# A change to a kernel

A Trainium2 kernel in Tile for eight cores. Each change is traced through the code before it is run; then its result is given, and at the end why.

## The inputs

From the reference program:

~~~python
kernel_name = 'mk_adj_resnorm_d2_adj_512_ea45e1'
~~~

The reference program's inputs, by name, type and shape, before any split over the cores:

~~~text
x: bfloat16 [3327, 512]
adj: bfloat16 [3327, 3327]
L0_gnn_W: bfloat16 [4, 512, 128]
L0_gnn_b: bfloat16 [4, 128]
L0_gnn_a_self: bfloat16 [4, 128]
L0_gnn_a_neigh: bfloat16 [4, 128]
L1_gnn_W_sa: bfloat16 [512, 512]
L1_gnn_a_sa: bfloat16 [1, 1024]
L1_gnn_W_gcnb: bfloat16 [512, 512]
L1_gnn_b_gcnb: bfloat16 [512]
L1_gnn_Wa: bfloat16 [1, 1024]
L1_gnn_ba: bfloat16 [1]
L1_gnn_Wb: bfloat16 [1, 1024]
L1_gnn_bb: bfloat16 [1]
~~~

## The kernel

This version passes the check below.

~~~python
from concourse import mybir
import concourse.bass as bass
from concourse.expressions import smin
from concourse.masks import make_identity
BF = mybir.dt.bfloat16
F32 = mybir.dt.float32
ALU = mybir.AluOpType
AF = mybir.ActivationFunctionType
ET = mybir.EngineType
GROUPS = [list(range(8))]
D = 512
H = 4
NR = 416
NJ = [128, 128, 128, 32]
OFF = [0, 128, 288, 256]
POOL_SLOTS = {0, 2, 4, 6, 9, 12, 14, 17, 19, 22}
def ti(s):
    return 3 * (s % 8) + s // 8 if s < 24 else s
def input_shard_spec():
    return {}
def kernel(tc, ins, outs):
    nc = tc.nc
    with tc.manual_schedule(engines={ET.PE, ET.Activation, ET.DVE, ET.Pool, ET.SP}):
        body(tc, nc, ins, outs[0])
def body(tc, nc, ins, out):
    x, adj = ins["x"], ins["adj"]
    pid = nc.partition_id()
    q0 = pid * 128
    ra = pid * 16 + 3072
    rb = smin(pid * 16 + 3200, 3311)
    ctx = []
    def open_pool(**k):
        p = tc.tile_pool(**k)
        ctx.append(p)
        return p.__enter__()
    cst = open_pool(name="cst", bufs=1)
    pp = open_pool(name="psum", bufs=8, space=bass.MemoryType.PSUM)
    work = open_pool(name="work", bufs=2)
    ppool = open_pool(name="ppool", bufs=10)
    def bank(dt=F32):
        return pp.tile([128, 512 if dt == F32 else 1024], dt, name="bank", tag="bank")
    W0 = cst.tile([128, H, 4, 128], BF, name="W0")
    nc.scalar.dma_start(out=W0[:], in_=ins["L0_gnn_W"][:, :, :].rearrange("h (p c) o -> p h c o", c=4))
    sm = cst.tile([8, 128], BF, name="sm")
    brow = cst.tile([1, 2, D], BF, name="brow")
    Xo = cst.tile([128, 4, D], BF, name="Xo")
    nc.vector.memset(Xo[:, 3, :], 0.0)
    xm = x[0:3072, :].rearrange("(j q) f -> q j f", j=3)
    am = adj[0:3072, :].rearrange("(j q) f -> q j f", j=3)
    nc.sync.dma_start(out=sm[0:4, :], in_=ins["L0_gnn_a_self"][:, :])
    nc.scalar.dma_start(out=sm[4:8, :], in_=ins["L0_gnn_a_neigh"][:, :])
    nc.sync.dma_start(out=Xo[:, 0:3, :], in_=xm[bass.ds(q0, 128), :, :])
    nc.sync.dma_start(out=Xo[0:16, 3, :], in_=x[bass.ds(ra, 16), :])
    nc.sync.dma_start(out=Xo[16:32, 3, :], in_=x[bass.ds(rb, 16), :])
    Ac = [cst.tile([128, 3, 1024 if cc < 3 else 256], BF, name=f"Ac{cc}", tag=f"big{cc}") for cc in range(4)]
    A3 = cst.tile([128, 3328], BF, name="A3")
    nc.vector.memset(A3[:], 0.0)
    def load_a(eng, cc):
        lo, w = 1024 * cc, (1024 if cc < 3 else 255)
        eng.dma_start(out=Ac[cc][:, :, 0:w], in_=am[bass.ds(q0, 128), :, lo:lo + w])
    load_a(nc.sync, 0)
    nc.sync.dma_start(out=A3[0:16, 0:3327], in_=adj[bass.ds(ra, 16), :])
    nc.sync.dma_start(out=A3[16:32, 0:3327], in_=adj[bass.ds(rb, 16), :])
    nc.scalar.dma_start(out=brow[:, 0, :], in_=ins["L0_gnn_b"][:, :].rearrange("(a h) o -> a (h o)", a=1))
    ident = cst.tile([128, 128], BF, name="ident")
    make_identity(nc, ident[:])
    ones = cst.tile([128, 128], BF, name="ones")
    nc.vector.memset(ones[:], 1.0)
    warm = cst.tile([128, D], BF, name="warm")
    nc.vector.memset(warm[:], 0.0)
    bw = bank()
    def filler(k, n=512):
        for _ in range(k):
            nc.tensor.matmul(bw[:, 0:n], lhsT=warm[:, 0:128], rhs=warm[:, 0:n], start=True, stop=True)
    filler(12)
    mhalf = cst.tile([128, 1], F32, name="mhalf")
    nc.vector.memset(mhalf[:], -0.5)
    town = cst.tile([128, 4, H], F32, name="town")
    nc.vector.memset(town[:], 0.0)
    sown = cst.tile([128, 4, H], F32, name="sown")
    nc.vector.memset(sown[:], 0.0)
    A25 = cst.tile([128, 4, 128], BF, name="A25")
    nc.gpsimd.memset(A25[:], 0.0)
    def arow(s, j):
        if s == 25:
            return A25[:, j, :]
        if j == 3:
            return A3[:, 128 * s:128 * s + 128]
        return Ac[s // 8][:, j, 128 * (s % 8):128 * (s % 8) + 128]
    aT = cst.tile([128, 8], BF, name="aT")
    b = bank(BF)
    nc.tensor.transpose(b[:, 0:8], sm[:], ident[:8, :8])
    nc.vector.tensor_copy(aT[:], b[:, 0:8])
    def wT(src, dst, engs):
        for h2 in range(2):
            b = bank(BF)
            for hi in range(2):
                for c in range(4):
                    nc.tensor.transpose(b[:, 512 * hi + 128 * c:512 * hi + 128 * c + 128], src(c, 2 * h2 + hi), ident[:])
            dv = dst[:, 2 * h2:2 * h2 + 2, :].rearrange("p a b -> p (a b)")
            if engs[h2] == 0:
                nc.vector.tensor_copy(dv, b[:])
            else:
                nc.scalar.copy(dv, b[:])
    W0T = cst.tile([128, 4, D], BF, name="W0T", tag="WT")
    wT(lambda c, h: W0[:, h, c, :], W0T, (0, 1))
    XT = cst.tile([128, 4, NR], BF, name="XT", tag="XT")
    for c2 in range(2):
        b = bank(BF)
        bv = b[:].rearrange("p (c n) -> p c n", c=2)
        for ci in range(2):
            for j in range(4):
                nc.tensor.transpose(bv[:, ci, OFF[j]:OFF[j] + NJ[j]], Xo[:, j, (2 * c2 + ci):D:4], ident[:, :NJ[j]])
        if c2 == 0:
            nc.vector.tensor_copy(XT[:, 0:2, :], bv[:, :, 0:NR])
        else:
            nc.scalar.copy(XT[:, 2:4, :], bv[:, :, 0:NR])
    filler(2, 384)
    b = bank()
    Wa = cst.tile([128, 4, 8], BF, name="Wa")
    bv = b[:, 0:32].rearrange("p (c k) -> p c k", c=4)
    for h in range(H):
        for c in range(4):
            nc.tensor.matmul(bv[:, c, h:8:4], lhsT=W0T[:, h, 128 * c:128 * c + 128], rhs=aT[:, h:8:4], start=True, stop=True)
    nc.vector.tensor_copy(Wa[:], bv)
    tall = cst.tile([128, 26, H], F32, name="tall")
    FA = [cst.tile([128, 8 if j < 3 else 2, 516], BF, name=f"FA{j}", tag=f"fa{j}") for j in range(4)]
    AT = cst.tile([128, 26, NR], BF, name="AT")
    abank = {}
    def build_mm(s0):
        b = bank(BF)
        bv = b[:].rearrange("p (c n) -> p c n", c=2)
        for si in range(2):
            for j in range(4):
                nc.tensor.transpose(bv[:, si, OFF[j]:OFF[j] + NJ[j]], arow(s0 + si, j), ident[:, :NJ[j]])
        abank[s0] = bv
    def build_ev(s0, eng):
        if eng == 0:
            nc.vector.tensor_copy(AT[:, s0:s0 + 2, :], abank[s0][:, :, 0:NR])
        else:
            nc.scalar.copy(AT[:, s0:s0 + 2, :], abank[s0][:, :, 0:NR])
    filler(2, 384)
    with tc.collective(replica_groups=GROUPS, shared_outs=[tall[:]] + [f[:] for f in FA], sems=5) as cc:
        sem = cc.sems
        b = bank()
        for j in range(4):
            for c in range(4):
                nc.tensor.matmul(b[:NJ[j], 8 * j:8 * j + 8], lhsT=XT[:, c, OFF[j]:OFF[j] + NJ[j]], rhs=Wa[:, c, :],
                                 start=c == 0, stop=c == 3)
        nc.vector.tensor_copy(town[:, 0:3, :], b[:, 0:24].rearrange("p (j h) -> p j h", h=8)[:, :, 4:8])
        nc.vector.tensor_copy(town[0:32, 3, :], b[0:32, 28:32])
        nc.vector.memset(Ac[1][0:1, 0, 0:2], 0.0)
        inc = cc.remote_dma_broadcast_einops(
            tall[:, 0:24, :].rearrange("p (r j) h -> p r (j h)", j=3), town[:, 0:3, :].rearrange("p j h -> p (j h)"),
            remote_sem=sem[0], repeat="R p f -> S p R f")
        inc += cc.remote_dma_broadcast_einops(tall[:, 24, :], town[0:16, 3, :], remote_sem=sem[0], repeat="R p f -> S (R p) f")
        inc += cc.remote_dma_broadcast_einops(tall[:, 25, :], town[16:32, 3, :], remote_sem=sem[0], repeat="R p f -> S (R p) f")
        nc.vector.tensor_copy(sown[:, 0:3, :], b[:, 0:24].rearrange("p (j h) -> p j h", h=8)[:, :, 0:4])
        nc.vector.tensor_copy(sown[0:32, 3, :], b[0:32, 24:28])
        wown = cst.tile([128, 4, H], F32, name="wown")
        nc.scalar.activation(wown[:], town[:], AF.Exp)
        u = cst.tile([128, H, NR], BF, name="u", tag="u")
        sB = cst.tile([128, NR], F32, name="sB", tag="sB")
        def own_s(h):
            b = bank()
            for c in range(4):
                nc.tensor.matmul(b[:, 0:NR], lhsT=Wa[:, c, h:h + 1].to_broadcast([128, 128]), rhs=XT[:, c, :], start=c == 0, stop=c == 3)
            if h < 3:
                nc.scalar.activation(u[:, h, :], b[:, 0:NR], AF.Exp, scale=0.8)
            else:
                nc.vector.tensor_copy(sB[:], b[:, 0:NR])
        finc = {}
        fbank = {}
        def feats_mm(j):
            n = NJ[j]
            b = bank()
            for c in range(4):
                nc.tensor.matmul(b[:n, :], lhsT=XT[:, c, OFF[j]:OFF[j] + n], rhs=W0[:, :, c, :], start=c == 0, stop=False)
            nc.tensor.matmul(b[:n, :], lhsT=ones[0:1, 0:n], rhs=brow[:, 0, :], start=False, stop=True)
            fbank[j] = b
        def feats(j):
            n = NJ[j]
            b = fbank[j]
            f = cst.tile([128, H, 129], BF, name=f"fo{j}", tag=f"fo{j}")
            nc.vector.tensor_tensor(f[:n, :, 0:128], b[:n, :].rearrange("p (h o) -> p h o", h=H),
                                    wown[:n, j, :].unsqueeze(2).to_broadcast([n, H, 128]), ALU.mult)
            nc.vector.tensor_copy(f[:n, :, 128:129], wown[:n, j, :].unsqueeze(2))
            fs = f[:].rearrange("p h o -> p (h o)")
            if j < 3:
                finc[j] = cc.remote_dma_broadcast_einops(FA[j][:], fs, remote_sem=sem[1 + j], repeat="R p f -> S p R f")
            else:
                i0 = cc.remote_dma_broadcast_einops(FA[3][:, 0, :], fs[0:16], remote_sem=sem[4], repeat="R p f -> S (R p) f")
                i0 += cc.remote_dma_broadcast_einops(FA[3][:, 1, :], fs[16:32], remote_sem=sem[4], repeat="R p f -> S (R p) f")
                finc[3] = i0
        own_s(0)
        build_mm(0)
        build_ev(0, 0)
        own_s(1)
        own_s(2)
        own_s(3)
        load_a(nc.sync, 1)
        load_a(nc.sync, 2)
        load_a(nc.sync, 3)
        build_mm(2)
        build_ev(2, 0)
        feats_mm(0)
        build_mm(4)
        feats_mm(1)
        build_mm(6)
        feats_mm(2)
        feats_mm(3)
        cc.wait_inc(sem[0], inc, acquire=[tall[:]])
        nt8 = cst.tile([128, 26, H], F32, name="nt8")
        nc.vector.tensor_scalar(nt8[:], tall[:], -0.8, None, ALU.mult)
        v = cst.tile([128, 26, H], F32, name="v")
        nc.scalar.activation(v[:], nt8[:], AF.Exp)
        feats(0)
        build_ev(4, 1)
        build_ev(6, 1)
        nc.gpsimd.tensor_copy(A25[:, 0:3, 0:112], Ac[3][:, :, 128:240])
        nc.gpsimd.tensor_copy(A25[:, 0:3, 113:128], Ac[3][:, :, 240:255])
        nc.gpsimd.tensor_copy(A25[0:32, 3, 0:112], A3[0:32, 3200:3312])
        nc.gpsimd.tensor_copy(A25[0:32, 3, 113:128], A3[0:32, 3312:3327])
        acc = [bank() for _ in range(4)]
        accR = bank()
        def aslice(jn, h):
            q = 4 * jn + h
            return acc[q // 3], 129 * (q % 3)
        pend = []
        done = [0, 0]
        def flush():
            for (P, f) in pend:
                for h in range(H):
                    nc.tensor.matmul(accR[32 * h:32 * h + 32, 0:129], lhsT=P[:, h, OFF[3]:OFF[3] + 32], rhs=f[:, 129 * h:129 * h + 129],
                                     start=done[1] == 0, stop=done[1] == 25, tile_position=(0, 32 * h), skip_group_check=True)
                done[1] += 1
            pend.clear()
        def mm(s, P):
            f = FA[s // 8][:, s % 8, :]
            for jn in range(3):
                for h in range(H):
                    a, o = aslice(jn, h)
                    nc.tensor.matmul(a[:, o:o + 129], lhsT=P[:, h, OFF[jn]:OFF[jn] + 128], rhs=f[:, 129 * h:129 * h + 129],
                                     start=(done[0] == 0 and o == 0), stop=done[0] == 25, skip_group_check=True)
            done[0] += 1
            pend.append((P, f))
            if done[0] % 5 == 0 or done[0] == 26:
                flush()
        Ps, Pts, rrs = {}, {}, {}
        due = []
        WsT = cst.tile([128, 4, D], BF, name="WsT", tag="WT")
        aT1 = cst.tile([128, 24], BF, name="aT1")
        V = cst.tile([128, 4, 2], BF, name="V")
        def act_r(i):
            rrs[i] = work.tile([128, NR], F32, name="rr", bufs=3)
            nc.scalar.activation(rrs[i][:], sB[:], AF.Relu, bias=tall[:, ti(i), 3:4])
        def mask(i):
            P = ppool.tile([128, H, NR], BF, name="P", tag="P")
            eng = nc.gpsimd if i in POOL_SLOTS else nc.vector
            eng.tensor_tensor(P[:], Pts.pop(i)[:], AT[:, i, :].unsqueeze(1).to_broadcast([128, H, NR]), ALU.mult)
            Ps[i] = P
            due.append((i + (4 if i in POOL_SLOTS else 1), i))
            due.sort()
        def step(i):
            if i % 2 == 0 and i + 8 < 26:
                build_mm(i + 8)
            Pts[i] = work.tile([128, H, NR], BF, name="Pt", tag="Pt", bufs=4)
            if i + 1 < 26:
                act_r(i + 1)
            nc.scalar.activation(Pts[i][:, 3, :], rrs.pop(i)[:], AF.Exp, scale=0.8, bias=nt8[:, ti(i), 3:4])
            if i % 2 == 1 and i + 7 < 26:
                build_ev(i + 7, 1)
            for h in range(3):
                nc.vector.tensor_scalar(Pts[i][:, h, :], u[:, h, :], v[:, ti(i), h:h + 1], None, ALU.max)
            if i > 0:
                mask(i - 1)
            if i in (1, 2, 3):
                feats(i)
            for _ in range(2):
                if i >= 5 and due and due[0][0] <= i - 1:
                    s_ = due.pop(0)[1]
                    mm(s_, Ps.pop(s_))
            if i == 14:
                b = bank(BF)
                nc.tensor.transpose(b[:, 0:24], sm1[:], ident[:24, :24])
                nc.scalar.copy(aT1[:], b[:, 0:24])
                wT(lambda c, o: Wsa[:, c, 128 * o:128 * o + 128], WsT, (1, 1))
            if i == 19:
                b = bank()
                bv = b[:, 0:8].rearrange("p (c k) -> p c k", c=4)
                for c in range(4):
                    for oc in range(4):
                        nc.tensor.matmul(bv[:, c, :], lhsT=WsT[:, oc, 128 * c:128 * c + 128], rhs=aT1[:, oc:8:4], start=oc == 0, stop=oc == 3)
                nc.scalar.copy(V[:], bv)
        act_r(0)
        for i in range(4):
            step(i)
        for j in range(4):
            cc.wait_inc(sem[1 + j], finc[j], acquire=[FA[j][:]])
    Wsa = cst.tile([128, 4, D], BF, name="Wsa")
    nc.vector.memset(Wsa[0:1, 0, 0:2], 0.0)
    nc.sync.dma_start(out=Wsa[:], in_=ins["L1_gnn_W_sa"][:, :].rearrange("(c p) f -> p c f", p=128))
    Wg = cst.tile([128, 4, D], BF, name="Wg")
    nc.sync.dma_start(out=Wg[:], in_=ins["L1_gnn_W_gcnb"][:, :].rearrange("(c p) f -> p c f", p=128))
    sm1 = cst.tile([24, 128], BF, name="sm1")
    nc.sync.dma_start(out=sm1[0:8, :], in_=ins["L1_gnn_a_sa"][:, :].rearrange("a (c p) -> (a c) p", p=128))
    nc.sync.dma_start(out=sm1[8:16, :], in_=ins["L1_gnn_Wa"][:, :].rearrange("a (c p) -> (a c) p", p=128))
    nc.sync.dma_start(out=sm1[16:24, :], in_=ins["L1_gnn_Wb"][:, :].rearrange("a (c p) -> (a c) p", p=128))
    nc.sync.dma_start(out=brow[:, 1, :], in_=ins["L1_gnn_b_gcnb"][:].rearrange("(a f) -> a f", a=1))
    bab = cst.tile([1, 2], BF, name="bab")
    nc.sync.dma_start(out=bab[:, 0:1], in_=ins["L1_gnn_ba"][:].rearrange("(a f) -> a f", a=1))
    nc.sync.dma_start(out=bab[:, 1:2], in_=ins["L1_gnn_bb"][:].rearrange("(a f) -> a f", a=1))
    for i in range(4, 26):
        step(i)
    mask(25)
    for _, s in due:
        mm(s, Ps.pop(s))
    def ln_a(y, n, eps):
        st = work.tile([128, 6], F32, name="st")
        nc.vector.bn_stats(st[:n, :], y)
        return st, y, n, eps
    def ln_b(q):
        st, y, n, eps = q
        mv = work.tile([128, 2], F32, name="mv", bufs=3)
        nc.vector.bn_aggr(mv[:n, :], st[:n, :])
        ve = work.tile([128, 1], F32, name="ve")
        nc.vector.tensor_scalar(ve[:n, :], mv[:n, 1:2], eps, None, ALU.add)
        rstd = work.tile([128, 1], F32, name="rstd", bufs=3)
        nc.gpsimd.tensor_tensor(rstd[:n, :], ve[:n, :], mhalf[:n, :], ALU.pow)
        return y, n, mv, rstd
    def ln_c(q, dst):
        y, n, mv, rstd = q
        nc.vector.tensor_scalar(dst, y, mv[:n, 0:1], rstd[:n, :], ALU.subtract, ALU.mult)
    def layernorm(y, n, dst, eps):
        ln_c(ln_b(ln_a(y, n, eps)), dst)
    at = cst.tile([128, 4, D], BF, name="at")
    def norm(j):
        rz = work.tile([128, H], F32, name="rz", bufs=4)
        if j < 3:
            for h in range(H):
                a, o = aslice(j, h)
                nc.vector.reciprocal(rz[:, h:h + 1], a[:, o + 128:o + 129])
            for h in range(H):
                a, o = aslice(j, h)
                nc.scalar.activation(at[:, j, 128 * h:128 * h + 128], a[:, o:o + 128], AF.Relu, scale=rz[:, h:h + 1])
        else:
            nc.vector.reciprocal(rz[:, 0:1], accR[:, 128:129])
            for h in range(H):
                nc.scalar.activation(at[0:32, 3, 128 * h:128 * h + 128], accR[32 * h:32 * h + 32, 0:128], AF.Relu,
                                     scale=rz[32 * h:32 * h + 32, 0:1])
    x1 = cst.tile([128, 4, D], BF, name="x1")
    nc.gpsimd.memset(x1[:, 3, :], 0.0)
    x1T = cst.tile([128, 4, NR], BF, name="x1T", tag="XT")
    XA = [cst.tile([128, 8 if j < 3 else 2, D], BF, name=f"XA{j}", tag=f"big{j}") for j in range(4)]
    sro = cst.tile([128, 4], F32, name="sro")
    nc.gpsimd.memset(sro[:], 0.0)
    sra = cst.tile([128, 26], F32, name="sra")
    with tc.collective(replica_groups=GROUPS, shared_outs=[sra[:]] + [t[:] for t in XA], sems=5) as cc:
        sem = cc.sems
        xinc = {}
        def send_x(j):
            if j < 3:
                xinc[j] = cc.remote_dma_broadcast_einops(XA[j][:], x1[:, j, :], remote_sem=sem[1 + j], repeat="R p f -> S p R f")
            else:
                i0 = cc.remote_dma_broadcast_einops(XA[3][:, 0, :], x1[0:16, 3, :], remote_sem=sem[4], repeat="R p f -> S (R p) f")
                i0 += cc.remote_dma_broadcast_einops(XA[3][:, 1, :], x1[16:32, 3, :], remote_sem=sem[4], repeat="R p f -> S (R p) f")
                xinc[3] = i0
        bsr = bank()
        ys = {}
        def y_bn(j):
            n = NJ[j]
            y = work.tile([128, D], BF, name="y", bufs=3)
            nc.vector.tensor_tensor(y[:n, :], at[:n, j, :], Xo[:n, j, :], ALU.add)
            ys[j] = ln_a(y[:n, :], n, 1e-5)
        def x_fin(j):
            n = NJ[j]
            ln_c(ys.pop(j), x1[:n, j, :])
            if j < 2:
                send_x(j)
        def x_t(j):
            n = NJ[j]
            b = bank(BF)
            bv = b[:, 0:512].rearrange("p (c n) -> p c n", c=4)
            for c in range(4):
                nc.tensor.transpose(bv[:, c, 0:n], x1[:, j, 128 * c:128 * c + 128], ident[:, :n])
            nc.scalar.copy(x1T[:, :, OFF[j]:OFF[j] + n], bv[:, :, 0:n])
            for c in range(4):
                nc.tensor.matmul(bsr[:n, j:j + 1], lhsT=x1T[:, c, OFF[j]:OFF[j] + n], rhs=V[:, c, 1:2], start=c == 0, stop=c == 3)
        norm(0)
        norm(1)
        y_bn(0)
        ys[0] = ln_b(ys[0])
        norm(2)
        y_bn(1)
        x_fin(0)
        ys[1] = ln_b(ys[1])
        norm(3)
        x_t(0)
        y_bn(2)
        x_fin(1)
        ys[2] = ln_b(ys[2])
        x_t(1)
        y_bn(3)
        x_fin(2)
        ys[3] = ln_b(ys[3])
        x_t(2)
        x_fin(3)
        x_t(3)
        nc.vector.tensor_copy(sro[:, 0:3], bsr[:, 0:3])
        nc.vector.tensor_copy(sro[0:32, 3:4], bsr[0:32, 3:4])
        inc = cc.remote_dma_broadcast_einops(sra[:, 0:24].rearrange("p (r j) -> p r j", j=3), sro[:, 0:3], remote_sem=sem[0], repeat="R p f -> S p R f")
        inc += cc.remote_dma_broadcast_einops(sra[:, 24:25], sro[0:16, 3:4], remote_sem=sem[0], repeat="R p f -> S (R p) f")
        inc += cc.remote_dma_broadcast_einops(sra[:, 25:26], sro[16:32, 3:4], remote_sem=sem[0], repeat="R p f -> S (R p) f")
        send_x(2)
        send_x(3)
        cc.wait_inc(sem[0], inc, acquire=[sra[:]])
        for j in range(4):
            cc.wait_inc(sem[1 + j], xinc[j], acquire=[XA[j][:]])
    slB = cst.tile([128, NR], F32, name="slB", tag="sB")
    b = bank()
    for c in range(4):
        nc.tensor.matmul(b[:, 0:NR], lhsT=V[:, c, 0:1].to_broadcast([128, 128]), rhs=x1T[:, c, :], start=c == 0, stop=c == 3)
    nc.scalar.copy(slB[:], b[:, 0:NR])
    x1d = cst.tile([128, 4, D], BF, name="x1d")
    nc.vector.tensor_scalar(x1d[:, 0:3, :], x1[:, 0:3, :], 2.0, None, ALU.mult)
    nc.vector.tensor_scalar(x1d[0:32, 3, :], x1[0:32, 3, :], 2.0, None, ALU.mult)
    esum = cst.tile([128, NR], F32, name="esum")
    nc.gpsimd.memset(esum[:], 0.0)
    nsr = cst.tile([128, 2, 26], F32, name="nsr")
    nc.vector.tensor_scalar(nsr[:, 0, :], sra[:], -1.0, None, ALU.mult)
    nc.vector.tensor_scalar(nsr[:, 1, :], sra[:], -0.01, None, ALU.mult)
    CH = ((0, 288, (0, 1, 3)), (288, NR, (2,)))
    es = []
    def egroup(g):
        s0, ns = 4 * g, min(4, 26 - 4 * g)
        Eq = ppool.tile([128, H, NR], BF, name="Eq", tag="P")
        E1 = work.tile([128, H, NR], BF, name="E1", tag="Pt", bufs=4)
        E2 = work.tile([128, H, NR], BF, name="E2", tag="Pt", bufs=4)
        for k in range(ns):
            s = s0 + k
            nc.scalar.activation(E1[:, k, :], slB[:], AF.Exp, scale=-1.0, bias=nsr[:, 0, ti(s):ti(s) + 1])
            nc.scalar.activation(E2[:, k, :], slB[:], AF.Exp, scale=-0.01, bias=nsr[:, 1, ti(s):ti(s) + 1])
        nc.vector.tensor_tensor(E1[:, 0:ns, :], E1[:, 0:ns, :], E2[:, 0:ns, :], ALU.min)
        nc.vector.tensor_tensor(Eq[:, 0:ns, :], E1[:, 0:ns, :], AT[:, s0:s0 + ns, :], ALU.mult)
        for k in range(ns):
            nc.gpsimd.tensor_tensor(esum[:], esum[:], Eq[:, k, :], ALU.add)
            es.append(Eq[:, k, :])
    def xcol(s, c):
        return XA[s // 8][:, s % 8, 128 * c:128 * c + 128]
    tsT = cst.tile([128, 4, NR], BF, name="tsT", tag="u")
    uT = cst.tile([128, 4, NR], BF, name="uT")
    ab = cst.tile([128, 4, 2], F32, name="ab")
    gb = cst.tile([128, 4, D], BF, name="gb")
    rden = cst.tile([128, 4], F32, name="rden")
    ox = [None] * 4
    def gates(j):
        n = NJ[j]
        ns = slice(OFF[j], OFF[j] + n)
        b = bank()
        for c in range(4):
            nc.tensor.matmul(b[:n, 0:2], lhsT=tsT[:, c, ns], rhs=aT1[:, 8 + c:24:8], start=c == 0, stop=False)
        for c in range(4):
            nc.tensor.matmul(b[:n, 0:2], lhsT=x1T[:, c, ns], rhs=aT1[:, 12 + c:24:8], start=False, stop=False)
        nc.tensor.matmul(b[:n, 0:2], lhsT=ones[0:1, 0:n], rhs=bab[:], start=False, stop=True)
        nc.scalar.activation(ab[:n, j, :], b[:n, 0:2], AF.Tanh, scale=0.5)
        nc.vector.tensor_scalar(ab[:n, j, :], ab[:n, j, :], 0.5, 0.5, ALU.mult, ALU.add)
        g = bank()
        for c in range(4):
            nc.tensor.matmul(g[:n, :], lhsT=tsT[:, c, ns], rhs=Wg[:, c, :], start=c == 0, stop=False)
        nc.tensor.matmul(g[:n, :], lhsT=ones[0:1, 0:n], rhs=brow[:, 1, :], start=False, stop=True)
        nc.scalar.activation(gb[:n, j, :], g[:n, :], AF.Copy, scale=ab[:n, j, 1:2])
    def den(j):
        n = NJ[j]
        b = bank()
        nc.tensor.matmul(b[:n, 0:1], lhsT=esb[:, OFF[j]:OFF[j] + n], rhs=ones[:, 0:1], start=True, stop=True)
        nc.vector.tensor_scalar(rden[:n, j:j + 1], b[:n, 0:1], 1e-5, None, ALU.add)
        nc.vector.reciprocal(rden[:n, j:j + 1], rden[:n, j:j + 1])
        nc.vector.tensor_tensor(rden[:n, j:j + 1], rden[:n, j:j + 1], ab[:n, j, 0:1], ALU.mult)
    def out_rows(j):
        n = NJ[j]
        hh = bank()
        for c in range(4):
            nc.tensor.matmul(hh[:n, :], lhsT=uT[:, c, OFF[j]:OFF[j] + n], rhs=Wsa[:, c, :], start=c == 0, stop=c == 3)
        z = work.tile([128, D], F32, name="z")
        nc.vector.scalar_tensor_tensor(z[:n, :], hh[:n, :], rden[:n, j:j + 1], gb[:n, j, :], ALU.mult, ALU.add)
        sg = work.tile([128, D], BF, name="sg")
        nc.scalar.activation(sg[:n, :], z[:n, :], AF.Tanh, scale=0.5)
        y = work.tile([128, D], BF, name="y", bufs=3)
        nc.vector.tensor_tensor(y[:n, :], sg[:n, :], x1d[:n, j, :], ALU.add)
        o = cst.tile([128, D], BF, name=f"ox{j}", tag=f"fo{j}")
        layernorm(y[:n, :], n, o[:n, :], 4e-5)
        ox[j] = o
    def agg(lo, hi, rhs, slots, accs):
        for s in slots:
            for c in range(4):
                nc.tensor.matmul(accs[c][:, 0:hi - lo], lhsT=xcol(s, c), rhs=rhs(s)[:, lo:hi], start=s == 0, stop=s == 25)
    def evac(dst, lo, hi, accs, engs):
        for c in range(4):
            if engs[c] == 0:
                nc.vector.tensor_copy(dst[:, c, lo:hi], accs[c][:, 0:hi - lo])
            else:
                nc.scalar.copy(dst[:, c, lo:hi], accs[c][:, 0:hi - lo])
    at_rhs = lambda s: AT[:, s, :]
    e_rhs = lambda s: es[s]
    accT = [bank() for _ in range(4)]
    agg(0, 288, at_rhs, range(26), accT)
    for g in range(4):
        egroup(g)
    evac(tsT, 0, 288, accT, (0, 0, 0, 0))
    for g in range(4, 7):
        egroup(g)
    esb = cst.tile([128, NR], BF, name="esb")
    nc.gpsimd.tensor_copy(esb[:], esum[:])
    accE = [bank() for _ in range(4)]
    agg(0, 288, e_rhs, range(26), accE)
    evac(uT, 0, 288, accE, (0, 1, 0, 1))
    for j in (0, 1, 3):
        gates(j)
    for j in range(4):
        if j != 2:
            den(j)
    OA = [cst.tile([128, 8 if j < 3 else 2, D], BF, name=f"OA{j}", tag=f"fa{j}") for j in range(4)]
    om = out[0:3072, :].rearrange("(j r p) f -> j p r f", r=8, j=3, p=128)
    with tc.collective(replica_groups=GROUPS, shared_outs=[t[:] for t in OA], sems=4) as cc:
        sem = cc.sems
        def send_o(j):
            o = ox[j]
            if j < 3:
                i0 = cc.remote_dma_broadcast_einops(OA[j][:], o[:], remote_sem=sem[j], repeat="R p f -> S p R f")
            else:
                i0 = cc.remote_dma_broadcast_einops(OA[3][:, 0, :], o[0:16], remote_sem=sem[3], repeat="R p f -> S (R p) f")
                i0 += cc.remote_dma_broadcast_einops(OA[3][:, 1, :], o[16:32], remote_sem=sem[3], repeat="R p f -> S (R p) f")
            return i0
        oinc = {}
        for j in (0, 1, 3):
            out_rows(j)
            oinc[j] = send_o(j)
        for j in (0, 1, 3):
            cc.wait_inc(sem[j], oinc[j], acquire=[OA[j][:]])
        nc.sync.dma_start(out=om[0], in_=OA[0][:])
        nc.sync.dma_start(out=om[1], in_=OA[1][:])
        nc.sync.dma_start(out=out[3072:3200, :], in_=OA[3][:, 0, :])
        nc.sync.dma_start(out=out[3200:3312, :], in_=OA[3][0:112, 1, :])
        nc.sync.dma_start(out=out[3312:3327, :], in_=OA[3][113:128, 1, :])
        accT = [bank() for _ in range(4)]
        agg(288, NR, at_rhs, range(26), accT)
        evac(tsT, 288, NR, accT, (0, 1, 0, 1))
        accE = [bank() for _ in range(4)]
        agg(288, NR, e_rhs, range(12), accE)
        gates(2)
        den(2)
        agg(288, NR, e_rhs, range(12, 26), accE)
        evac(uT, 288, NR, accE, (0, 1, 0, 1))
        out_rows(2)
        oinc[2] = send_o(2)
        cc.wait_inc(sem[2], oinc[2], acquire=[OA[2][:]])
    nc.sync.dma_start(out=om[2], in_=OA[2][:])
    for p in reversed(ctx):
        p.__exit__(None, None, None)
~~~

## The check

Each version is built for the chip and then run in the instruction-level simulator with its race detector on. The run must end, and the outputs must be finite and agree with the reference within bounds. A version can fail by a data race, a semaphore race, a deadlock, NaN or inf, wrong values, a read of memory that it has not written, or a refusal by the build. The simulator fills memory that was never written with NaN and refuses most reads of bytes that still belong to an earlier tile. Tile gives a tile its slot at its first write; tiles of one tag take their slots in the order in which the code first writes them, while other ready work may be reordered; a deadlock over slots is found when the kernel is built.

## Change 1, to the kernel above

~~~diff
--- before.py
+++ after.py
@@ -39,12 +39,16 @@
     ppool = open_pool(name="ppool", bufs=10)
     def bank(dt=F32):
         return pp.tile([128, 512 if dt == F32 else 1024], dt, name="bank", tag="bank")
+    warm = cst.tile([128, D], BF, name="warm")
+    nc.vector.memset(warm[:], 0.0)
+    A3 = cst.tile([128, 3328], BF, name="A3")
+    nc.vector.memset(A3[:], 0.0)
     W0 = cst.tile([128, H, 4, 128], BF, name="W0")
     nc.scalar.dma_start(out=W0[:], in_=ins["L0_gnn_W"][:, :, :].rearrange("h (p c) o -> p h c o", c=4))
     sm = cst.tile([8, 128], BF, name="sm")
     brow = cst.tile([1, 2, D], BF, name="brow")
     Xo = cst.tile([128, 4, D], BF, name="Xo")
-    nc.vector.memset(Xo[:, 3, :], 0.0)
+    nc.gpsimd.memset(Xo[:, 3, :], 0.0)
     xm = x[0:3072, :].rearrange("(j q) f -> q j f", j=3)
     am = adj[0:3072, :].rearrange("(j q) f -> q j f", j=3)
     nc.sync.dma_start(out=sm[0:4, :], in_=ins["L0_gnn_a_self"][:, :])
@@ -53,8 +57,6 @@
     nc.sync.dma_start(out=Xo[0:16, 3, :], in_=x[bass.ds(ra, 16), :])
     nc.sync.dma_start(out=Xo[16:32, 3, :], in_=x[bass.ds(rb, 16), :])
     Ac = [cst.tile([128, 3, 1024 if cc < 3 else 256], BF, name=f"Ac{cc}", tag=f"big{cc}") for cc in range(4)]
-    A3 = cst.tile([128, 3328], BF, name="A3")
-    nc.vector.memset(A3[:], 0.0)
     def load_a(eng, cc):
         lo, w = 1024 * cc, (1024 if cc < 3 else 255)
         eng.dma_start(out=Ac[cc][:, :, 0:w], in_=am[bass.ds(q0, 128), :, lo:lo + w])
@@ -66,8 +68,6 @@
     make_identity(nc, ident[:])
     ones = cst.tile([128, 128], BF, name="ones")
     nc.vector.memset(ones[:], 1.0)
-    warm = cst.tile([128, D], BF, name="warm")
-    nc.vector.memset(warm[:], 0.0)
     bw = bank()
     def filler(k, n=512):
         for _ in range(k):
@@ -192,17 +192,14 @@
                 i0 = cc.remote_dma_broadcast_einops(FA[3][:, 0, :], fs[0:16], remote_sem=sem[4], repeat="R p f -> S (R p) f")
                 i0 += cc.remote_dma_broadcast_einops(FA[3][:, 1, :], fs[16:32], remote_sem=sem[4], repeat="R p f -> S (R p) f")
                 finc[3] = i0
+        own_s(3)
         own_s(0)
         build_mm(0)
         build_ev(0, 0)
         own_s(1)
         own_s(2)
-        own_s(3)
         load_a(nc.sync, 1)
-        load_a(nc.sync, 2)
-        load_a(nc.sync, 3)
         build_mm(2)
-        build_ev(2, 0)
         feats_mm(0)
         build_mm(4)
         feats_mm(1)
@@ -214,9 +211,6 @@
         nc.vector.tensor_scalar(nt8[:], tall[:], -0.8, None, ALU.mult)
         v = cst.tile([128, 26, H], F32, name="v")
         nc.scalar.activation(v[:], nt8[:], AF.Exp)
-        feats(0)
-        build_ev(4, 1)
-        build_ev(6, 1)
         nc.gpsimd.tensor_copy(A25[:, 0:3, 0:112], Ac[3][:, :, 128:240])
         nc.gpsimd.tensor_copy(A25[:, 0:3, 113:128], Ac[3][:, :, 240:255])
         nc.gpsimd.tensor_copy(A25[0:32, 3, 0:112], A3[0:32, 3200:3312])
@@ -244,7 +238,7 @@
                                      start=(done[0] == 0 and o == 0), stop=done[0] == 25, skip_group_check=True)
             done[0] += 1
             pend.append((P, f))
-            if done[0] % 5 == 0 or done[0] == 26:
+            if done[0] in (5, 10, 15, 20, 24, 26):
                 flush()
         Ps, Pts, rrs = {}, {}, {}
         due = []
@@ -280,21 +274,22 @@
                 if i >= 5 and due and due[0][0] <= i - 1:
                     s_ = due.pop(0)[1]
                     mm(s_, Ps.pop(s_))
-            if i == 14:
+            if i == 24:
                 b = bank(BF)
                 nc.tensor.transpose(b[:, 0:24], sm1[:], ident[:24, :24])
                 nc.scalar.copy(aT1[:], b[:, 0:24])
-                wT(lambda c, o: Wsa[:, c, 128 * o:128 * o + 128], WsT, (1, 1))
-            if i == 19:
-                b = bank()
-                bv = b[:, 0:8].rearrange("p (c k) -> p c k", c=4)
-                for c in range(4):
-                    for oc in range(4):
-                        nc.tensor.matmul(bv[:, c, :], lhsT=WsT[:, oc, 128 * c:128 * c + 128], rhs=aT1[:, oc:8:4], start=oc == 0, stop=oc == 3)
-                nc.scalar.copy(V[:], bv)
         act_r(0)
-        for i in range(4):
-            step(i)
+        step(0)
+        feats(0)
+        nc.vector.memset(Ac[2][0:1, 0, 0:2], 0.0)
+        load_a(nc.sync, 2)
+        load_a(nc.sync, 3)
+        build_ev(2, 1)
+        step(1)
+        build_ev(4, 1)
+        step(2)
+        build_ev(6, 1)
+        step(3)
         for j in range(4):
             cc.wait_inc(sem[1 + j], finc[j], acquire=[FA[j][:]])
     Wsa = cst.tile([128, 4, D], BF, name="Wsa")
@@ -313,8 +308,15 @@
     for i in range(4, 26):
         step(i)
     mask(25)
+    wT(lambda c, o: Wsa[:, c, 128 * o:128 * o + 128], WsT, (1, 1))
     for _, s in due:
         mm(s, Ps.pop(s))
+    b = bank()
+    bv = b[:, 0:8].rearrange("p (c k) -> p c k", c=4)
+    for c in range(4):
+        for oc in range(4):
+            nc.tensor.matmul(bv[:, c, :], lhsT=WsT[:, oc, 128 * c:128 * c + 128], rhs=aT1[:, oc:8:4], start=oc == 0, stop=oc == 3)
+    vbank = bv
     def ln_a(y, n, eps):
         st = work.tile([128, 6], F32, name="st")
         nc.vector.bn_stats(st[:n, :], y)
@@ -337,9 +339,12 @@
     def norm(j):
         rz = work.tile([128, H], F32, name="rz", bufs=4)
         if j < 3:
-            for h in range(H):
+            h = 0
+            while h < H:
                 a, o = aslice(j, h)
-                nc.vector.reciprocal(rz[:, h:h + 1], a[:, o + 128:o + 129])
+                k = min(H - h, 3 - o // 129)
+                nc.vector.reciprocal(rz[:, h:h + k], a[:, o + 128:o + 129 * k:129])
+                h += k
             for h in range(H):
                 a, o = aslice(j, h)
                 nc.scalar.activation(at[:, j, 128 * h:128 * h + 128], a[:, o:o + 128], AF.Relu, scale=rz[:, h:h + 1])
@@ -370,7 +375,7 @@
         def y_bn(j):
             n = NJ[j]
             y = work.tile([128, D], BF, name="y", bufs=3)
-            nc.vector.tensor_tensor(y[:n, :], at[:n, j, :], Xo[:n, j, :], ALU.add)
+            (nc.vector if j == 0 else nc.gpsimd).tensor_tensor(y[:n, :], at[:n, j, :], Xo[:n, j, :], ALU.add)
             ys[j] = ln_a(y[:n, :], n, 1e-5)
         def x_fin(j):
             n = NJ[j]
@@ -388,6 +393,7 @@
                 nc.tensor.matmul(bsr[:n, j:j + 1], lhsT=x1T[:, c, OFF[j]:OFF[j] + n], rhs=V[:, c, 1:2], start=c == 0, stop=c == 3)
         norm(0)
         norm(1)
+        nc.scalar.copy(V[:], vbank)
         y_bn(0)
         ys[0] = ln_b(ys[0])
         norm(2)
~~~

### Trace

1. The diff in order.
   - Prologue: `warm` and `A3` with their DVE memsets go to the top, and the `Xo[:, 3, :]` memset goes to `nc.gpsimd`.
   - `own_s(3)` goes first. `load_a` 2 and 3 and `build_ev(2, 0)` leave the pre-wait area.
   - `feats(0)`, `build_ev(4, 1)` and `build_ev(6, 1)` leave the area after `v`.
   - The flush counts become 5, 10, 15, 20, 24, 26.
   - The step-14 work splits: the `aT1` part goes to step 24, and `wT` and the V matmuls go after the loop into `vbank`.
   - The first four steps are unrolled, with `feats(0)`, a memset of `Ac[2]`, the two loads and the evacuations between them.
   - `norm` takes strided reciprocals, `y_bn` uses gpsimd for j>0, and V is copied after `norm(1)`.

2. Prologue. `warm` is written before `filler(12)`, and `A3` before its two row DMAs. The `Xo[:, 3, :]` memset still precedes the DMAs into rows 0:16 and 16:32 in the text. The overlap is a write after a write on a tile that Tile tracks, so the DMAs wait for Pool instead of DVE. GpSimd may write SBUF. This is closed.

3. `own_s(3)` first. It writes `sB` from a bank by `nc.vector.tensor_copy(sB[:], b[:, 0:NR])`. Its inputs `Wa` and `XT` are ready, and `act_r(0)` reads `sB` much later. Closed by that copy.

4. PSUM banks before step 0. The unevacuated banks are builds 2, 4 and 6 and feats 0 to 3, which is 7 of 8. `bw` has ended with the last filler, and the `own_s` banks end at their copies. In step 0, `build_mm(8)` takes the 8th. Does anything need a ninth before one is freed? `feats(0)` frees one, then `build_ev(2, 1)`, then step 1 runs `build_ev(8, 1)` and `feats(1)`, and then comes `build_ev(4, 1)`. By `build_mm(10)` in step 2 the live banks are build 6 and feats 2 and 3. No cycle over banks shows here.

5. Evacuations against masks. `mask(0)` runs in step 1 and reads `AT[:, 0]`, written by `build_ev(0, 0)`. `mask(2)` runs in step 3 after `build_ev(2, 1)`, and `mask(4)` in step 5 after `build_ev(4, 1)`. `mask(6)` is in step 7 after `build_ev(6, 1)`. Each slice has its writer ahead.

6. The moved loads. `build_mm(8)` to `build_mm(14)` read `Ac[1]`, which `load_a(nc.sync, 1)` still fills early. `build_mm(16)` runs in step 8 and reads `Ac[2]`, loaded after step 0. The new `nc.vector.memset(Ac[2][0:1, 0, 0:2], 0.0)` is overwritten by the load, which Tile orders after it. So `Ac[2]` is sound for its readers.

7. Who reads `Ac[3]` first? The unmoved lines after `v` are `nc.gpsimd.tensor_copy(A25[:, 0:3, 0:112], Ac[3][:, :, 128:240])` and the same for columns 240:255. They stand before `act_r(0)`, `step(0)`, `feats(0)` and the new place of `load_a(nc.sync, 3)`. In the version before, the load stood ahead of `build_mm(2)` and so ahead of these copies. Does another line write `Ac[3]` earlier? The prologue loads only `load_a(nc.sync, 0)`; the middle loads only chunk 1; the memset at `town` touches `Ac[1]`, and the new one touches `Ac[2]`. The list comprehension only declares the tile. No writer of `Ac[3]` exists before the two copies.

8. What the copies then do. Dependencies follow the order of the trace: the copy is a read with no earlier write, and the later load becomes a write after that read. So the load is held behind the copies rather than feeding them. `Ac[3]` has the tag `big3` with one slot and has not been written, so the copies read bytes that nobody filled. This holds on every schedule, since no edge can make a read see a write that is traced later. If it went on, `A25` would carry NaN into `build_mm(24)` and the output, but the bad read comes first.

9. Remaining places: flush counts. Counts 20, 24 and 26 flush 5, 4 and then 2 entries; `done[1]` still ends at 25 on the last one, which gives `stop`. `P` holds are no longer than before.

10. `aT1` and V. In step 24 `sm1` has been loaded, and the bank joins 5 accumulator banks. `wT` uses two banks in turn, and `WsT` is written before the V matmuls. `vbank` is copied to `V` after `norm(1)`, ahead of `x_t(0)`, the first reader. At `x_t(0)` the live banks are at most acc 4, accR, `vbank`, the transpose bank and `bsr`, which is 8.

11. Reciprocals. j=0, h=0: o=0, k=3, slice 128:387:129 gives 128, 257, 386. j=1, h=0: o=129, k=2, slice 257:387:129 gives 257, 386. j=2, h=0: o=258, k=1 gives 386, then k=3 in the next bank. The columns match the old single reads. In `y_bn`, the op is an add and `at` and `Xo` are SBUF tiles, so GpSimd is legal here; the Trainium skill bars it from PSUM.

12. Weighing. The bank counts, evacuations, reciprocals and V path close. The `A25` copies precede the only load of `Ac[3]`, which is certain on every schedule and is met early. The forecast is a refused read of memory never written; NaN would be its follow-on effect.

Verdict before the run: it reads memory that it has not written, or goes out of bounds (chance of passing: 3 in 100).

### Result

The version read memory that it had not written, or went out of bounds.

~~~text
concourse.bass_interp.WorkerFailure: Worker process crashed during simulation: 1 (exit code 1), 2 (exit code 1), 4 (exit code 1)
Worker 1 raised RuntimeError: Attempt to read data for sbuf tensor Ac3_133 (id: 15) accessed memory that's uninitialized
(The other workers' errors are in this exception's `raised`, and on stderr.)
~~~

## Trying a fix

Steps 7 and 8 found it: `Ac3_133` in worker 1's message is `Ac[3]`, read by the two `nc.gpsimd.tensor_copy` lines into `A25` before the moved `load_a(nc.sync, 3)`. The repair must trace that load ahead of its copies; moving the copies keeps the late load.

~~~diff
--- before.py
+++ after.py
@@ -212,8 +212,4 @@
         v = cst.tile([128, 26, H], F32, name="v")
         nc.scalar.activation(v[:], nt8[:], AF.Exp)
-        nc.gpsimd.tensor_copy(A25[:, 0:3, 0:112], Ac[3][:, :, 128:240])
-        nc.gpsimd.tensor_copy(A25[:, 0:3, 113:128], Ac[3][:, :, 240:255])
-        nc.gpsimd.tensor_copy(A25[0:32, 3, 0:112], A3[0:32, 3200:3312])
-        nc.gpsimd.tensor_copy(A25[0:32, 3, 113:128], A3[0:32, 3312:3327])
         acc = [bank() for _ in range(4)]
         accR = bank()
@@ -291,4 +287,8 @@
         build_ev(6, 1)
         step(3)
+        nc.gpsimd.tensor_copy(A25[:, 0:3, 0:112], Ac[3][:, :, 128:240])
+        nc.gpsimd.tensor_copy(A25[:, 0:3, 113:128], Ac[3][:, :, 240:255])
+        nc.gpsimd.tensor_copy(A25[0:32, 3, 0:112], A3[0:32, 3200:3312])
+        nc.gpsimd.tensor_copy(A25[0:32, 3, 113:128], A3[0:32, 3312:3327])
         for j in range(4):
             cc.wait_inc(sem[1 + j], finc[j], acquire=[FA[j][:]])
~~~

The copies now follow `load_a(nc.sync, 3)` in the trace, so each waits for written bytes, and they still precede `build_mm(24)` in step 16, the first transpose that reads `A25`. Pool waits there only for a load that depends on no later Pool work. The tiles and their sizes stay as they are. The remaining risk is a fault hidden behind the early stop, in the late `V` path; that path recounts cleanly. Chance of passing: 88 in 100.

The patched version passed the check.

The pass confirms that the copies now find a written `Ac[3]`. It is a cure that gives up no part of the change: the late load stays and only the four copies move. It does not prove any one hunk alone, and the patched version was not run on a chip. The forecast's "Pool waits there only for a load" is too narrow: the last two copies also depend on the two prologue DMAs into `A3`.

## Why change 1 failed

The deciding rule is that a read is fed only by writes issued ahead of it; a load issued later becomes a write after that read. It is Tile's tracking of accesses in code order. Before the change, the load stood ahead of `build_mm(2)`, and so ahead of the copies.

By the code a chip would be harmed too (not run): `A25` would take whatever bytes lay in `Ac[3]`, and nothing copies again.

The trace in hindsight. The forecast was right, by the right cause. Step 7 decided it by listing every earlier writer of the tile and finding none, and step 8 drew the order.

One side claim is false. Step 9 says "`P` holds are no longer than before". The old test `done[0] % 5 == 0` flushed the 25th tile at once. The new list skips 25, so that tile waits until 26. The longest hold is unchanged, with five entries pending at most. Step 1 also has a slip that does not bear on the verdict: it lists the V matmuls with the step-14 work, but they stood under `if i == 19`.

The recounted bank totals of 7 and then 8 in step 4, the 8 in step 10 (an upper bound, since `vbank` has already been copied by then in code order) and the columns 128, 257, 386 in step 11 hold. The crash alone leaves the flush step open. The patched version keeps its lines and passes, which settles it for the simulator.

To carry over. When a change moves a DMA load later, list every reader of the loaded tile, including small side copies on another engine that stayed in place, and check that the load is still issued ahead of each one.
